# Performer attention block followed by an expert-choice mixture of experts

A Trainium2 kernel in Tile, and a series of changes to it. Each change is traced through the code, then its result is given.

The kernel first runs attention, an MLP and gating over eight batches of 512 tokens, storing normalised tokens and router scores in `xg`, and the running sum beside the residual in `acc`. It then selects 512 tokens per expert by a bitwise threshold search, turns the selections into row indices, and for each expert gathers rows and runs two matrix products; for every expert but the last it scatter-adds the weighted rows with GpSimd DMAs. Experts below `L0` add into `acc`; later ones that scatter add into `late`, which was filled with zeros, and `gather_sum`, `gather_late` and `sum_late` join both for the rows that the experts after `L0` chose. While the last three experts run, `load_z`, `S`, `A` and `X` normalise whole batches into `out`, and `put_rows` overwrites the late experts' rows. Tile slots order the reuse of SBUF and PSUM, and `behind` adds explicit waits between scatters, gathers and loads of one table.

## The inputs

The reference program's inputs, by name, type and shape:

~~~text
L0_attn_video: float32 [8, 512, 256]
L0_attn_Wq: float32 [256, 256]
L0_attn_bq: float32 [256]
L0_attn_Wk: float32 [256, 256]
L0_attn_bk: float32 [256]
L0_attn_Wv: float32 [256, 256]
L0_attn_bv: float32 [256]
L0_attn_Wo: float32 [256, 256]
L0_attn_bo: float32 [256]
L0_attn_proj: float32 [64, 16]
L0_attn_W1: float32 [1024, 256]
L0_attn_b1: float32 [1024]
L0_attn_W2: float32 [256, 1024]
L0_attn_b2: float32 [256]
L0_attn_g2: float32 [256]
L0_attn_be2: float32 [256]
L0_attn_g3: float32 [256]
L0_attn_be3: float32 [256]
L0_ffn_gate_w: float32 [8, 256]
L0_ffn_ln_w: float32 [256]
L0_ffn_ln_b: float32 [256]
L0_ffn_fc1s: float32 [8, 1024, 256]
L0_ffn_b1s: float32 [8, 1024]
L0_ffn_fc2s: float32 [8, 256, 1024]
L0_ffn_b2s: float32 [8, 256]
~~~

## The kernel

This version passes the check below. Parts that the changes do not touch are left out, as marked.

~~~python
from contextlib import ExitStack
import concourse.bass as bass
import concourse.tile as tile
from concourse import bass_isa, mybir
from concourse.bass import ts
from concourse.masks import make_identity
from concourse._compat import with_exitstack
F32 = mybir.dt.float32
BF = mybir.dt.bfloat16
I32 = mybir.dt.int32
AF = mybir.ActivationFunctionType
ALU = mybir.AluOpType
AX = mybir.AxisListType
PSUM = bass.MemoryType.PSUM
DRAM = bass.MemoryType.DRAM
BV, BO, B2, G2, BE2, G3, BE3 = range(7)
C_BQ, C_BK, C_B1, C_B1S, C_LNW, C_LNB = 0, 2, 4, 12, 76, 78
@with_exitstack
def performer_moe_kernel(
    ctx: ExitStack,
    tc: tile.TileContext,
    x_in: bass.AP,
# ... lines 23 to 36 left out
):
    nc = tc.nc
    P = 128
    T, D = x_in.shape
    NB, NT = 8, 4
    NC = T // P
    TB = NT * P
    KD = D // P
    H, DH, M = 16, 16, 64
    HC = H // KD
    FF = w1.shape[1]
    NF = FF // P
    E = gw.shape[1]
    CAP = T // E
    NJ = CAP // P
    XG = D + E + 1
    NORM = DH ** -0.25
    RATIO = M ** -0.5
    EPS_K = 1e-4
    LN_EPS = 1e-5
    const = ctx.enter_context(tc.tile_pool(name="const", bufs=1))
    small = ctx.enter_context(tc.tile_pool(name="small", bufs=4))
    dram = ctx.enter_context(tc.tile_pool(name="dram", bufs=1, space=DRAM))
    xg = dram.tile([T, XG], F32, name="xg")
    acc = dram.tile([T, 2 * D], F32, name="acc")
    late = dram.tile([T, D], F32, name="late")
    ident = const.tile([P, P], F32, name="ident")
    make_identity(nc, ident)
    mhalf = const.tile([P, NT], F32, name="mhalf")
    nc.gpsimd.memset(mhalf, -0.5)
    rows_sb = const.tile([P, 7, D], F32, name="rows_sb")
    cols_sb = const.tile([P, cols.shape[1]], F32, name="cols_sb")
    scores = const.tile([P, 2, NC // 2, E], F32, name="scores")
    sp = ctx.enter_context(tc.tile_pool(name="sp", bufs=1))
    mod_i = sp.tile([P, P], I32, name="mod_i")
    nc.gpsimd.iota(mod_i, pattern=[[-1, P]], base=P, channel_multiplier=1)
    nc.vector.tensor_scalar(mod_i, mod_i, E - 1, None, ALU.bitwise_and)
    same = sp.tile([P, P], BF, name="same")
    nc.vector.tensor_scalar(same, mod_i, 0.0, None, ALU.is_equal)
    before = sp.tile([P, P], BF, name="before")
    nc.gpsimd.affine_select(
# ... lines 78 to 80 left out
    ones_w = sp.tile([P, 2 * P], BF, name="ones_w")
    nc.gpsimd.memset(ones_w, 1.0)
    one_c = sp.tile([P, 1], F32, name="one_c")
    nc.gpsimd.memset(one_c, 1.0)
    pcol = sp.tile([P, 1], F32, name="pcol")
# ... lines 86 to 89 left out
    ccol = sp.tile([P, NC, NJ], BF, name="ccol")
    nc.gpsimd.iota(
        ccol, pattern=[[1, 2], [2, NC // 2], [0, NJ]], base=0, channel_multiplier=0,
        allow_small_or_imprecise_dtypes=True,
    )
    lane = sp.tile([P, P, NC], BF, name="lane")
# ... lines 96 to 99 left out
    jcol = sp.tile([P, NC, NJ], BF, name="jcol")
    nc.gpsimd.iota(
        jcol, pattern=[[0, NC], [1, NJ]], base=0, channel_multiplier=0,
        allow_small_or_imprecise_dtypes=True,
    )
    def row(i):
        return rows_sb[:, i, :]
    def row_n(i, n):
        return rows_sb[:, i : i + 1, :].to_broadcast([P, n, D])
    def ln_stats(src, n, tag):
        st = small.tile([P, n, 6], F32, tag="st", name=f"st_{tag}")
        mv = small.tile([P, n, 2], F32, tag="mv", name=f"mv_{tag}")
        rs = small.tile([P, n], F32, tag="rs", name=f"rs_{tag}")
        for i in range(n):
            nc.vector.bn_stats(st[:, i, :], src[:, i, 0:D])
            nc.vector.bn_aggr(mv[:, i, :], st[:, i, :])
        nc.gpsimd.tensor_scalar(rs, mv[:, :, 1], LN_EPS, None, ALU.add)
        nc.gpsimd.tensor_tensor(rs, rs, mhalf[:, :n], ALU.pow)
        return mv, rs
    def plain(dst, src, mv, rs, i):
        nc.vector.tensor_scalar(
            dst, src, mv[:, i, 0:1], rs[:, i : i + 1], ALU.subtract, ALU.mult
        )
    def affine(dst, src, mv, rs, i, gi, bi):
        nc.vector.scalar_tensor_tensor(
            dst, src, mv[:, i, 0:1], row(gi), ALU.subtract, ALU.mult
        )
        nc.vector.scalar_tensor_tensor(
            dst, dst, rs[:, i : i + 1], row(bi), ALU.mult, ALU.add
        )
    def shift(mv, rs, n, tag):
        nb = small.tile([P, n], F32, tag="nb", name=f"nb_{tag}")
        nc.vector.scalar_tensor_tensor(nb, mv[:, :, 0], -1.0, rs, ALU.mult, ALU.mult)
        return nb
    def on_scalar(dst, src, nb, rs, i):
        nc.scalar.activation(
            dst, src, AF.Identity, bias=nb[:, i : i + 1], scale=rs[:, i : i + 1]
        )
    def ln_scalar(dst, src, n, tag):
        mv, rs = ln_stats(src, n, tag)
        nb = shift(mv, rs, n, tag)
        for i in range(n):
            on_scalar(dst[:, i, :], src[:, i, :], nb, rs, i)
        return mv, rs
    def ln_plain(dst, src, n, tag):
        mv, rs = ln_stats(src, n, tag)
        for i in range(n):
            plain(dst[:, i, :], src[:, i, :], mv, rs, i)
        return mv, rs
    def ln_affine(dst, src, n, gi, bi, tag):
        mv, rs = ln_stats(src, n, tag)
        for i in range(n):
            affine(dst[:, i, :], src[:, i, :], mv, rs, i, gi, bi)
    def transposed(pool, dst, src, tag):
        for c in range(KD):
            pt = pool.tile([P, TB], F32, tag="mm", name=f"pt_{tag}_{c}")
            for t in range(NT):
                nc.tensor.transpose(pt[:, ts(t, P)], src[:, t, ts(c, P)], ident)
            nc.scalar.copy(dst[:, c, :], pt)
    with ExitStack() as attn:
        ps_px = attn.enter_context(tc.tile_pool(name="ps_px", bufs=2, space=PSUM))
        ps_mm = attn.enter_context(tc.tile_pool(name="ps_mm", bufs=3, space=PSUM))
        ps_sm = attn.enter_context(tc.tile_pool(name="ps_sm", bufs=1, space=PSUM))
        wp = attn.enter_context(tc.tile_pool(name="w", bufs=1))
        a2 = attn.enter_context(tc.tile_pool(name="a2", bufs=2))
        a1 = attn.enter_context(tc.tile_pool(name="a1", bufs=1))
        x0s = {}
        zero = wp.tile([P, NT, D], F32, name="zero")
        nc.gpsimd.memset(zero, 0.0)
        def load_x(b):
            x0 = a2.tile([P, NT, D], F32, tag="x0", name=f"x0_{b}", bufs=4)
            nc.sync.dma_start(
                x0, x_in[b * TB : (b + 1) * TB, :].rearrange("(t p) d -> p t d", p=P)
            )
            x0s[b] = x0
        wq_sb = wp.tile([P, KD, D], F32, name="wq_sb")
        wk_sb = wp.tile([P, KD, D], F32, name="wk_sb")
        wv_sb = wp.tile([P, KD, D], F32, name="wv_sb")
        wo_sb = wp.tile([P, KD, D], F32, name="wo_sb")
        w1_sb = wp.tile([P, KD, FF], F32, name="w1_sb")
        w2_sb = wp.tile([P, NF, D], F32, name="w2_sb")
        gw_sb = wp.tile([P, KD, E], F32, name="gw_sb")
        pj = wp.tile([P, HC, M], F32, name="pj")
        nc.gpsimd.memset(pj, 0.0)
        nc.sync.dma_start(wk_sb, wk.rearrange("(c p) o -> p c o", p=P))
        nc.sync.dma_start(wq_sb, wq.rearrange("(c p) o -> p c o", p=P))
        nc.scalar.dma_start(cols_sb, cols)
        for h in range(HC):
            nc.scalar.dma_start(pj[h * DH : (h + 1) * DH, h, :], projT)
        nc.vector.tensor_scalar(pj, pj, NORM, None, ALU.mult)
        nc.sync.dma_start(wv_sb, wv.rearrange("(c p) o -> p c o", p=P))
        nc.scalar.dma_start(
            rows_sb.rearrange("p r d -> p (r d)"),
            rows.rearrange("r d -> (r d)").partition_broadcast(P),
        )
        nc.sync.dma_start(wo_sb, wo.rearrange("(c p) o -> p c o", p=P))
        nc.sync.dma_start(w1_sb, w1.rearrange("(c p) o -> p c o", p=P))
        nc.sync.dma_start(w2_sb, w2.rearrange("(c p) o -> p c o", p=P))
        nc.scalar.dma_start(gw_sb, gw.rearrange("(c p) o -> p c o", p=P))
        hsel = wp.tile([P, HC], F32, name="hsel")
# ... lines 200 to 209 left out
        for i in range(2):
            va = wp.tile([P, NT, H, DH + 1], F32, name=f"v_aug{i}")
            nc.gpsimd.memset(va, 1.0)
            v_augs.append(va)
            cb = wp.tile([P, H // 2, 2, DH + 1], F32, name=f"ctxb{i}")
            nc.gpsimd.memset(cb, 0.0)
            ctxs.append(cb)
        def project(b, xnT, w_sb, col, tag):
            qT = a1.tile([P, KD, TB], F32, tag=f"{tag}T", name=f"{tag}T_{b}")
            sq = a1.tile([P, KD, TB], F32, tag="sq", name=f"sq{tag}_{b}")
            for c in range(KD):
                pq = ps_mm.tile([P, TB], F32, tag="mm", name=f"p{tag}_{b}_{c}")
# ... lines 222 to 230 left out
            pd = ps_sm.tile([P, NT, H], F32, tag="sm", name=f"pd{tag}_{b}")
# ... lines 232 to 237 left out
            diag = small.tile([P, NT, H], F32, tag=f"diag{tag}", name=f"diag{tag}_{b}", bufs=2)
            nc.vector.tensor_copy(diag, pd)
            return qT, diag
        HG = HC // 2
        def heads(t, g):
            return t.rearrange("p (c g i) m -> p g c i m", c=KD, g=2)[:, g, :, :, :]
        def head_cols(t, g):
            return t.rearrange("p (c g i) -> p g c i", c=KD, g=2)[:, g, :, :]
        def raw_features(qT, t, tag):
            pxs = ps_px.tile([P, 2, KD, HG, M], F32, tag="px", name=tag)
            for c in range(KD):
                for g in range(2):
                    gs = slice(g * 64, (g + 1) * 64)
                    nc.tensor.matmul(
                        pxs[:, g, c, :, :].rearrange("p h m -> p (h m)"),
                        qT[gs, c, ts(t, P)],
                        pj[gs, g * HG : (g + 1) * HG, :].rearrange("p h m -> p (h m)"),
                        start=True, stop=True,
                    )
            return pxs
        xns, r1s, hTs = {}, {}, {}
        def normalise(b):
            load_x(b)
            xn = a2.tile([P, NT, D], F32, tag="xn", name=f"xn_{b}")
            ln_plain(xn, x0s[b], NT, f"a{b}")
            xns[b] = xn
        def attention(b):
            v_aug, ctxb = v_augs[b % 2], ctxs[b % 2]
            xn = xns.pop(b)
            xnT = a1.tile([P, KD, TB], F32, tag="xnT", name=f"xnT_{b}")
# ... lines 268 to 274 left out
            kp = a1.tile([P, NT, H, M], F32, tag="kp", name=f"kp_{b}")
            mxk = small.tile([P, NT, H], F32, tag="mxk", name=f"mxk_{b}", bufs=2)
# ... lines 277 to 288 left out
            mxt = small.tile([P, H], F32, tag="mxt", name=f"mxt_{b}", bufs=2)
            nc.vector.tensor_reduce(mxt, mxk.rearrange("p t h -> p h t"), AX.X, ALU.max)
            mxa = small.tile([P, H], F32, tag="mxa", name=f"mxa_{b}", bufs=2)
            nc.gpsimd.partition_all_reduce(mxa, mxt, P, bass_isa.ReduceOp.max)
            nstab = small.tile([P, H], F32, tag="nstab", name=f"nstab_{b}", bufs=2)
            nc.vector.tensor_scalar(nstab, mxa, -1.0, None, ALU.mult)
            for t in range(NT):
                pv = ps_mm.tile([P, D], F32, tag="mm", name=f"pv_{b}_{t}")
# ... lines 297 to 308 left out
            pc = ps_sm.tile([P, H // 2, 2, DH + 1], F32, tag="sm", name=f"pc_{b}")
# ... lines 310 to 328 left out
            r1 = a2.tile([P, NT, D], F32, tag="r1", name=f"r1_{b}", bufs=3)
            r1s[b] = r1
            qds, qpTs, ats = {}, {}, {}
            def features(t):
                qd = a2.tile([P, H, M], F32, tag="qd", name=f"qd_{b}_{t}")
                pxs = raw_features(qT, t, f"pxq_{b}_{t}")
                for g in range(2):
                    sh = small.tile([P, KD, HG], F32, tag="sh", name=f"sh_{b}_{t}_{g}")
# ... lines 337 to 345 left out
            def turned(t):
                qd = qds.pop(t)
                qpT = a2.tile([P, H // 2, P], F32, tag="qpT", name=f"qpT_{b}_{t}")
                for g in range(2):
                    pt = ps_mm.tile([P, 4, P], F32, tag="mm", name=f"ptq_{b}_{t}_{g}")
# ... lines 351 to 362 left out
            def read(t):
                qpT = qpTs.pop(t)
                po = ps_sm.tile([P, H, DH + 1], F32, tag="sm", name=f"po_{b}_{t}")
# ... lines 366 to 372 left out
                rden = small.tile([P, H], F32, tag="rden", name=f"rden_{b}_{t}")
                nc.vector.reciprocal(rden, po[:, :, DH])
                at = a2.tile([P, H, DH], F32, tag="at", name=f"at_{b}_{t}")
# ... lines 376 to 379 left out
            def projected(t):
                at = ats.pop(t)
                pt = ps_mm.tile([P, KD, P], F32, tag="mm", name=f"pta_{b}_{t}")
# ... lines 383 to 388 left out
                atT = a2.tile([P, KD, P], F32, tag="atT", name=f"atT_{b}_{t}")
                nc.scalar.copy(atT, pt)
                pw = ps_mm.tile([P, D], F32, tag="mm", name=f"pw_{b}_{t}")
# ... lines 392 to 418 left out
        def mlp(b):
            r1 = r1s[b]
            ln_affine(r1, r1, NT, G2, BE2, f"b{b}")
            xaT = a1.tile([P, KD, TB], F32, tag="xaT", name=f"xaT_{b}")
# ... lines 423 to 425 left out
            hT = a1.tile([P, NF, TB], F32, tag="hT", name=f"hT_{b}")
            hTs[b] = hT
            for f in range(NF):
                ph = ps_mm.tile([P, TB], F32, tag="mm", name=f"ph_{b}_{f}")
# ... lines 430 to 437 left out
                yield
            if b == NB - 1:
                return
            for t in range(NT):
                pw = ps_mm.tile([P, D], F32, tag="mm", name=f"pm_{b}_{t}")
                for f in range(NF):
# ... lines 444 to 446 left out
                    )
                nc.vector.tensor_tensor(r1[:, t, :], pw, r1[:, t, :], ALU.add)
                yield
        def chosen_from(b, pl):
            lm = small.tile([P, NT], F32, tag="lm", name=f"lm_{b}")
            nc.vector.tensor_reduce(lm, pl, AX.X, ALU.max)
            ex = small.tile([P, NT, E], F32, tag="ex", name=f"ex_{b}")
            nc.vector.tensor_tensor(
# ... lines 455 to 457 left out
            es = small.tile([P, NT], F32, tag="es", name=f"es_{b}")
# ... lines 459 to 465 left out
            )
            return sb
        def rescale(b, mv, rs, n, t0, sg):
            v2 = small.tile([P, n], F32, tag="v2", name=f"v2_{b}_{t0}")
            nc.gpsimd.tensor_tensor(v2, rs, rs, ALU.mult)
            nc.gpsimd.tensor_tensor(v2, v2, mv[:, :, 1], ALU.mult)
            nc.gpsimd.tensor_scalar(v2, v2, LN_EPS, None, ALU.add)
            nc.gpsimd.tensor_tensor(sg[:, t0 : t0 + n, 0], v2, mhalf[:, :n], ALU.pow)
        def store_inputs(b, xf, sg, sb):
            nc.gpsimd.tensor_copy(
                sg[:, :, 1 : 1 + E].rearrange("p (c k) e -> p c k e", k=2), sb
            )
            rows_b = xg[b * TB : (b + 1) * TB, :].rearrange("(t p) d -> p t d", p=P)
            nc.sync.dma_start(rows_b[:, :, D:XG], sg)
        def store_tokens(b, xf):
            for table in (acc[:, 0:D], xg[:, 0:D]):
                nc.sync.dma_start(
                    table[b * TB : (b + 1) * TB, :].rearrange("(t p) d -> p t d", p=P), xf
                )
        def store_zeros(b):
            nc.sync.dma_start(
                late[b * TB : (b + 1) * TB, :].rearrange("(t p) d -> p t d", p=P), zero
            )
        def store_x1(b, x1b):
            nc.sync.dma_start(
                acc[b * TB : (b + 1) * TB, D:].rearrange("(t p) d -> p t d", p=P), x1b
            )
        def logits(xfT, pl, t):
            for c in range(KD):
                nc.tensor.matmul(
                    pl[:, t, :], xfT[:, c, ts(t, P)], gw_sb[:, c, :],
                    start=(c == 0), stop=(c == KD - 1),
                )
        def gate(b):
            x0, r1 = x0s.pop(b), r1s.pop(b)
            ln_affine(r1, r1, NT, G3, BE3, f"c{b}")
            store_zeros(b)
            if b == 0:
                store_zeros(NB - 1)
            yield
            ln_scalar(r1, r1, NT, f"d{b}")
            x1b = a1.tile([P, NT, D], F32, tag="x1", name=f"x1_{b}", bufs=2)
            nc.gpsimd.tensor_tensor(x1b, r1, x0, ALU.add)
            store_x1(b, x1b)
            yield
            xf = a1.tile([P, NT, D], F32, tag="xf", name=f"xf_{b}", bufs=2)
            sg = small.tile([P, NT, E + 1], F32, tag="sg", name=f"sg_{b}", bufs=2)
            mv, rs = ln_scalar(xf, x1b, NT, f"e{b}")
            rescale(b, mv, rs, NT, 0, sg)
            store_tokens(b, xf)
            yield
            xfT = a1.tile([P, KD, TB], F32, tag="xfT", name=f"xfT_{b}")
            transposed(ps_mm, xfT, xf, f"f{b}")
            pl = ps_sm.tile([P, NT, E], F32, tag="sm", name=f"pl_{b}")
            for t in range(NT):
                logits(xfT, pl, t)
            store_inputs(b, xf, sg, chosen_from(b, pl))
        def last(b):
            hT = hTs.pop(b)
            x0, r1 = x0s.pop(b), r1s.pop(b)
            x1b = a1.tile([P, NT, D], F32, tag="x1", name=f"x1_{b}", bufs=2)
            xf = a1.tile([P, NT, D], F32, tag="xf", name=f"xf_{b}", bufs=2)
            sg = small.tile([P, NT, E + 1], F32, tag="sg", name=f"sg_{b}", bufs=2)
            xfT = a1.tile([P, KD, TB], F32, tag="xfT", name=f"xfT_{b}")
            pl = ps_sm.tile([P, NT, E], F32, tag="sm", name=f"pl_{b}")
            pws, lns = {}, {}
            def product(t):
                pws[t] = ps_mm.tile([P, D], F32, tag="mm", name=f"pm_{b}_{t}")
                for f in range(NF):
                    nc.tensor.matmul(
                        pws[t], hT[:, f, ts(t, P)], w2_sb[:, f, :],
                        start=(f == 0), stop=(f == NF - 1),
                    )
            def first(t):
                tt = slice(t, t + 1)
                nc.vector.tensor_tensor(r1[:, t, :], pws.pop(t), r1[:, t, :], ALU.add)
                lns["c", t] = ln_stats(r1[:, tt, :], 1, f"c{b}_{t}")
            def second(t):
                tt = slice(t, t + 1)
                mv, rs = lns.pop(("c", t))
                affine(r1[:, t, :], r1[:, t, :], mv, rs, 0, G3, BE3)
                lns["d", t] = ln_stats(r1[:, tt, :], 1, f"d{b}_{t}")
            def third(t):
                mv, rs = lns.pop(("d", t))
                on_scalar(r1[:, t, :], r1[:, t, :], shift(mv, rs, 1, f"d{b}_{t}"), rs, 0)
            def fourth(t):
                tt = slice(t, t + 1)
                nc.vector.tensor_tensor(x1b[:, t, :], r1[:, t, :], x0[:, t, :], ALU.add)
                lns["e", t] = ln_stats(x1b[:, tt, :], 1, f"e{b}_{t}")
            def fifth(t):
                mv, rs = lns["e", t]
                on_scalar(xf[:, t, :], x1b[:, t, :], shift(mv, rs, 1, f"e{b}_{t}"), rs, 0)
                pt = ps_mm.tile([P, KD, P], F32, tag="mm", name=f"pt_f{b}_{t}")
                for c in range(KD):
                    nc.tensor.transpose(pt[:, c, :], xf[:, t, ts(c, P)], ident)
                nc.scalar.copy(xfT[:, :, ts(t, P)], pt)
                if t > 0:
                    logits(xfT, pl, t - 1)
# ... lines 564 to 595 left out
    rp = ctx.enter_context(tc.tile_pool(name="rp", bufs=1))
    ep = ctx.enter_context(tc.tile_pool(name="ep", bufs=2))
    ps_mm = ctx.enter_context(tc.tile_pool(name="ps_me", bufs=4, space=PSUM))
    ps_tr = ctx.enter_context(tc.tile_pool(name="ps_tr", bufs=2, space=PSUM))
    ps_sm = ctx.enter_context(tc.tile_pool(name="ps_se", bufs=2, space=PSUM))
    def load_expert(e):
        w1e = ep.tile([P, KD, FF], F32, tag="w1e", name=f"w1e_{e}")
        nc.sync.dma_start(w1e, f1[e].rearrange("(c p) o -> p c o", p=P))
        w2e = ep.tile([P, NF, D], F32, tag="w2e", name=f"w2e_{e}")
        nc.sync.dma_start(w2e, f2[e].rearrange("(c p) o -> p c o", p=P))
        return w1e, w2e
    W = 2 * P
    pT = ps_tr.tile([P, 2, P], F32, tag="tr", name="pT")
# ... lines 609 to 614 left out
    b2s_sb = rp.tile([P, E, D], F32, name="b2s_sb")
# ... lines 616 to 619 left out
    hb_i = rp.tile([P, W], I32, tag="kb", name="hb_i", bufs=2)
    nc.vector.tensor_scalar(hb_i, pTf.bitcast(I32), 15, None, ALU.logical_shift_right)
    kh = rp.tile([P, W], F32, tag="kh", name="kh")
    nc.vector.tensor_copy(kh, hb_i)
    kl = rp.tile([P, W], F32, name="kl")
    khs = rp.tile([P, W], F32, tag="kb", name="khs", bufs=2)
    def low_bits():
        lb_i = rp.tile([P, W], I32, tag="kb", name="lb_i", bufs=2)
        nc.vector.tensor_scalar(lb_i, pTf.bitcast(I32), 0x7FFF, None, ALU.bitwise_and)
        yield
        nc.vector.tensor_copy(kl, lb_i)
        yield
        nc.vector.tensor_scalar(khs, kh, 32768.0, None, ALU.mult)
        yield
    def largest(keys, tag, beside):
        u = one_c
        for i in range(15):
            scale = 2.0 ** -(14 if i == 0 else 15 - i)
            junk = rp.tile([P, W], BF, tag="junk", name=f"junk_{tag}{i}")
            cnt = small.tile([P, 1], BF, tag="cnt", name=f"cnt_{tag}{i}")
# ... lines 640 to 644 left out
            pt = ps_sm.tile([P, 1], F32, tag="sm", name=f"ptot_{tag}{i}")
            nc.tensor.matmul(pt, same, cnt, start=True, stop=True)
            eb = small.tile([P, 1], F32, tag="eb", name=f"eb_{tag}{i}")
# ... lines 648 to 651 left out
            un = small.tile([P, 1], F32, tag="un", name=f"un_{tag}{i}")
# ... lines 653 to 656 left out
    hs = small.tile([P, 1], F32, tag="hs", name="hs")
    nc.vector.tensor_scalar(hs, uh, -0.5, 32768.0, ALU.add, ALU.mult)
    kc = rp.tile([P, W], F32, tag="kh", name="kc")
    nc.vector.scalar_tensor_tensor(kc, khs, hs, kl, ALU.subtract, ALU.add)
    ul = largest(kc, "l", iter(()))
    tl_ = small.tile([P, 1], F32, tag="thl", name="thl")
    nc.vector.tensor_scalar(tl_, ul, -0.5, None, ALU.add)
    above = rp.tile([P, W], BF, name="above")
    nc.vector.tensor_scalar(above, kc, tl_, None, ALU.is_gt)
    at_thr = rp.tile([P, W], BF, name="at_thr")
    nc.vector.tensor_scalar(at_thr, kc, tl_, None, ALU.is_equal)
    rk = rp.tile([P, 2, W], F32, name="rk")
    nc.vector.tensor_tensor_scan(rk[:, 0, :], ones_w, above, 0.0, ALU.mult, ALU.add)
    nc.vector.tensor_tensor_scan(rk[:, 1, :], ones_w, at_thr, 0.0, ALU.mult, ALU.add)
    cn = small.tile([P, 2], BF, tag="cn", name="cn")
    nc.vector.tensor_copy(cn, rk[:, :, W - 1])
    po = ps_sm.tile([P, 2], F32, tag="sm", name="poff")
# ... lines 674 to 679 left out
    val = rp.tile([P, 2, P], F32, name="val")
# ... lines 681 to 683 left out
    pv = ps_tr.tile([P, 2, NC // 2, E], F32, tag="tr", name="pslot")
# ... lines 685 to 688 left out
    slot_i = rp.tile([P, E, NC], I32, name="slot_i")
# ... lines 690 to 693 left out
    hi_i = rp.tile([P, E, NC], I32, name="hi_i")
    nc.vector.tensor_scalar(hi_i, slot_i, 7, None, ALU.arith_shift_right)
    hi = rp.tile([P, E, NC], BF, name="hi")
    nc.vector.tensor_copy(hi, hi_i)
    lo_i = rp.tile([P, E, NC], I32, name="lo_i")
    nc.vector.tensor_scalar(lo_i, slot_i, P - 1, None, ALU.bitwise_and)
    lo = rp.tile([P, E, NC], BF, name="lo")
    nc.vector.tensor_copy(lo, lo_i)
    hots, idxs = {}, {}
    def mark(e, lo_e):
        num = ep.tile([P, NC, 2, NJ], BF, tag="num", name=f"num_{e}")
        nc.vector.tensor_tensor(
            num[:, :, 0, :], hi[:, e, :].unsqueeze(2).to_broadcast([P, NC, NJ]), jcol,
            ALU.is_equal,
        )
        nc.vector.tensor_tensor(num[:, :, 1, :], num[:, :, 0, :], ccol, ALU.mult)
        nc.vector.tensor_scalar(num[:, :, 0, :], num[:, :, 0, :], pcol, None, ALU.mult)
        hot = ep.tile([P, P, NC], BF, tag="hot", name=f"hot_{e}", bufs=1)
        for h in range(2):
# ... lines 713 to 718 left out
    def number(e):
        hot, num = hots.pop(e)
        pi = ps_sm.tile([P, 2, NJ], F32, tag="sm", name=f"pi_{e}")
        for q in range(NC):
# ... lines 723 to 727 left out
        tl = small.tile([P, NJ], F32, tag="tl", name=f"tl_{e}")
        nc.vector.tensor_scalar(tl, pi[:, 1, :], float(P), None, ALU.mult)
        idx = rp.tile([P, NJ], I32, name=f"idx_{e}")
        nc.vector.tensor_tensor(idx, pi[:, 0, :], tl, ALU.add)
        idxs[e] = idx
    def rows_of(dst, table, idx, j):
        this = nc.gpsimd.indirect_dma_start(
            out=dst, out_offset=None, in_=table[:, :],
            in_offset=bass.IndirectOffsetOnAxis(ap=idx[:, j : j + 1], axis=0),
            bounds_check=T - 1, oob_is_err=True,
        )
        behind(table, this)
    scattered = {}
    apart = rp.tile([1, 1], F32, name="apart")
    def scatter(table, e, j, src, op=None):
        kw = {} if op is None else {"compute_op": op}
        nc.gpsimd.memset(apart, 0.0)
        this = nc.gpsimd.indirect_dma_start(
            out=table[:, :],
            out_offset=bass.IndirectOffsetOnAxis(ap=idxs[e][:, j : j + 1], axis=0),
            in_=src, in_offset=None,
            bounds_check=T - 1, oob_is_err=True, **kw,
        )
        groups = scattered.setdefault(table.name, {})
        if e not in groups:
            behind(table, this)
        for other in groups.setdefault(e, []):
            tc.declare_no_dep(this.ins, other.ins, reason="different rows")
        groups[e].append(this)
        return this
    def behind(table, this):
        groups = scattered.get(table.name, {})
        for other in groups.get(max(groups, default=0), []):
            tc.add_manual_dep(
                this.ins, other.ins.name,
                mybir.DependencyInfo(mybir.DependencyClass.Sync, mybir.DependencyReason.DATA),
                reason="each tile of a scatter has rows of its own",
            )
    ys, yTs, ggs, zgs, zls, hTs, zs, lns, rows_o = {}, {}, {}, {}, {}, {}, {}, {}, {}
    L0 = E - 3
    def gather(e, js=range(NJ)):
        if e not in ys:
            ys[e] = ep.tile([P, NJ, XG], F32, tag="y", name=f"y_{e}")
        for j in js:
            rows_of(ys[e][:, j, :], xg, idxs[e], j)
    def gather_sum(e):
        zgs[e] = ep.tile([P, NJ, 2 * D], F32, tag="zg", name=f"zg_{e}", bufs=3)
        for j in range(NJ):
            rows_of(zgs[e][:, j, :], acc, idxs[e], j)
    def gather_late(e):
        zls[e] = ep.tile([P, NJ, D], F32, tag="zl", name=f"zl_{e}", bufs=1)
        for j in range(NJ):
            rows_of(zls[e][:, j, :], late, idxs[e], j)
    def sum_late(e):
        zg = zgs[e][:, :, 0:D]
        nc.vector.tensor_tensor(zg, zg, zls.pop(e), ALU.add)
    def normalised(e, js=range(NJ)):
        y = ys[e]
        for j in js:
            nc.vector.tensor_scalar(
                y[:, j, 0:D], y[:, j, 0:D], y[:, j, D : D + 1], None, ALU.mult
            )
    def keep_scores(e):
        ggs[e] = small.tile([P, NJ], F32, tag="gg", name=f"gg_{e}")
        nc.vector.tensor_copy(ggs[e], ys[e][:, :, D + 1 + e])
    def turn(e, js=range(NJ)):
        y = ys[e]
        if e not in yTs:
            yTs[e] = ep.tile([P, KD, CAP], F32, tag="yT", name=f"yT_{e}")
        w = len(js) * P
        for c in range(KD):
            pt = ps_tr.tile([P, w], F32, tag="tr", name=f"pt_y{e}_{c}_{js[0]}")
            for i, j in enumerate(js):
                nc.tensor.transpose(pt[:, ts(i, P)], y[:, j, ts(c, P)], ident)
            nc.scalar.activation(
                yTs[e][:, c, js[0] * P : js[0] * P + w], pt, AF.Identity,
                bias=cols_sb[:, C_LNB + c : C_LNB + c + 1],
                scale=cols_sb[:, C_LNW + c : C_LNW + c + 1],
            )
    def hidden(e, f, cols=slice(0, CAP)):
        if e not in hTs:
            hTs[e] = ep.tile([P, NF, CAP], F32, tag="hTe", name=f"hTe_{e}")
        w1e, yT = ws[e][0], yTs[e]
        ph = ps_mm.tile(
            [P, cols.stop - cols.start], F32, tag="mm", name=f"phe_{e}_{f}_{cols.start}"
# ... lines 813 to 818 left out
        nc.scalar.activation(
            hTs[e][:, f, cols], ph, AF.Gelu_apprx_tanh, bias=cols_sb[:, col : col + 1]
        )
    def weighted(e, j):
        if j == 0:
            rows_o[e] = ep.tile([P, NJ, D], F32, tag="o", name=f"o_{e}")
        o, w2e, hT, g = rows_o[e][:, j, :], ws[e][1], hTs[e], ggs[e][:, j : j + 1]
        pw = ps_mm.tile([P, D], F32, tag="mm", name=f"pwe_{e}_{j}")
        for f in range(NF):
            nc.tensor.matmul(
                pw, hT[:, f, ts(j, P)], w2e[:, f, :], start=(f == 0), stop=(f == NF - 1)
            )
        nc.scalar.activation(o, pw, AF.Copy, scale=g)
        nc.vector.scalar_tensor_tensor(o, b2s_sb[:, e, :], g, o, ALU.mult, ALU.add)
    def add_rows(e, j):
        scatter(acc if e < L0 else late, e, j, rows_o[e][:, j, :], ALU.add)
    def load_z(b):
        zs[b] = ep.tile([P, NT, 2 * D], F32, tag="z", name=f"z_{b}", bufs=3)
        this = nc.sync.dma_start(
            zs[b], acc[b * TB : (b + 1) * TB, :].rearrange("(t p) d -> p t d", p=P)
        )
        behind(acc, this)
    def S(b):
        lns[b] = ln_stats(zs[b], NT, f"z{b}")
    def A(b, ts_=range(NT)):
        if ts_[0] == 0:
            mv, rs = lns[b]
            lns[b] = shift(mv, rs, NT, f"z{b}"), rs
        z, (nb, rs) = zs[b], lns[b]
        for t in ts_:
            on_scalar(z[:, t, 0:D], z[:, t, 0:D], nb, rs, t)
    def X(b):
        z = zs.pop(b)
        nc.vector.tensor_tensor(z[:, :, 0:D], z[:, :, 0:D], z[:, :, D:], ALU.add)
        nc.sync.dma_start(
            out[b * TB : (b + 1) * TB, :].rearrange("(t p) d -> p t d", p=P), z[:, :, 0:D]
        )
    def sum_rows(e, j):
        zj = zgs[e][:, j, 0:D]
        nc.vector.tensor_tensor(zj, zj, rows_o[e][:, j, :], ALU.add)
    def SR(e):
        lns["r", e] = ln_stats(zgs[e], NJ, f"r{e}")
    def AR(e, js=range(NJ)):
        if js[0] == 0:
            mv, rs = lns["r", e]
            lns["r", e] = shift(mv, rs, NJ, f"r{e}"), rs
        z, (nb, rs) = zgs[e], lns["r", e]
        for j in js:
            on_scalar(z[:, j, 0:D], z[:, j, 0:D], nb, rs, j)
    def XR(e):
        z = zgs[e]
        nc.vector.tensor_tensor(z[:, :, 0:D], z[:, :, 0:D], z[:, :, D:], ALU.add)
    def finish_row(e, j):
        mv, rs = lns.pop(("r", e, j))
        zj = zgs[e][:, j, :]
        plain(zj[:, 0:D], zj[:, 0:D], mv, rs, 0)
        nc.vector.tensor_tensor(zj[:, 0:D], zj[:, 0:D], zj[:, D:], ALU.add)
    def put_rows(e, js=range(NJ)):
        for j in js:
            scatter(out, e, j, zgs[e][:, j, 0:D])
    mark(0, lo[:, 0, :])
    number(0)
    gather(0)
    lo1 = rp.tile([P, NC], BF, name="lo1")
    nc.gpsimd.tensor_copy(lo1, lo[:, 1, :])
    halves = (range(0, NJ // 2), range(NJ // 2, NJ))
    for js in halves:
        normalised(0, js)
# ... lines 887 to 889 left out
    beside = {}
    def at(e, f, fn, *args):
        beside.setdefault((e, f), []).append(lambda: fn(*args))
    at(0, 0, mark, 1, lo1)
    at(0, 3, number, 1)
    at(0, 4, gather, 1)
    at(0, 8, normalised, 1)
    at(0, 8, keep_scores, 1)
    for e in range(2, E):
        k = (e - 2) // 2 if e > 2 else 0
        at(k, 9 if e % 2 == 0 else 3, mark, e, lo[:, e, :])
        at(k, 10 if e % 2 == 0 else 6, number, e)
        at(e - 1, 0, gather, e)
        at(e - 1, 5, normalised, e)
        at(e - 1, 5, keep_scores, e)
    for e in range(1, E):
        at(e - 1, 9, turn, e)
        if e + 1 < E:
            at(e, 0, lambda e=e: ws.__setitem__(e + 1, load_expert(e + 1)))
    for e in range(L0, E):
        at(e, 1, gather_sum, e)
        if e > L0:
            at(e, 2, gather_late, e)
            at(e, 7, sum_late, e)
        for j in range(NJ):
            at(e, 8 + j, sum_rows, e, j)
    for b in range(3):
        at(L0, 1, load_z, b)
    a, b, c = L0, L0 + 1, L0 + 2
    plan = [
        (a, 6, S, 0), (a, 8, S, 1), (a, 9, A, 0), (a, 10, X, 0), (a, 10, load_z, 3),
# ... lines 921 to 930 left out
    for item in plan:
        at(*item)
    for e in range(E):
        if e == 0:
            for js in halves:
                for f in range(NF):
                    hidden(e, f, slice(js[0] * P, (js[-1] + 1) * P))
                    if js[0] > 0:
                        for fn in beside.get((e, f), []):
                            fn()
        else:
            for f in range(NF):
                hidden(e, f)
                for fn in beside.get((e, f), []):
                    fn()
        for j in range(NJ):
            weighted(e, j)
            if e < E - 1:
                add_rows(e, j)
            for fn in beside.get((e, 8 + j), []):
                fn()
            if e == E - 1:
                if j > 0:
                    finish_row(e, j - 1)
                    if j == NJ - 1:
                        put_rows(e, range(j))
                lns["r", e, j] = ln_stats(zgs[e][:, j : j + 1, :], 1, f"r{e}_{j}")
        ws.pop(e)
    finish_row(E - 1, NJ - 1)
    put_rows(E - 1, range(NJ - 1, NJ))
def kernel(**inputs):
    import numpy as np
# ... lines 963 to 965 left out
    def by_partition(v):
        return v.reshape(-1, 128).T
    arrays = {
        "x_in": a["attn_video"].reshape(-1, 256),
# ... lines 970 to 992 left out
    args = [
        nc.dram_tensor(k, v.shape, mybir.dt.from_np(v.dtype), kind="ExternalInput").ap()
        for k, v in arrays.items()
    ]
    args.append(
        nc.dram_tensor("out_0", arrays["in_x_in"].shape, F32, kind="ExternalOutput").ap()
# ... lines 999 to 1004 left out
~~~

## The check

Each version is built for the chip and then run in the instruction-level simulator with its race detector on. The run must end, and the outputs must be finite and agree with the reference within bounds. A version can fail by a data race (a PSUM bank conflict among them), a semaphore race, a deadlock, NaN or inf, wrong values, a read of memory that it has not written, or a refusal by the build. The simulator fills memory that was never written with NaN and refuses most reads of bytes that still belong to an earlier tile. Tile gives a tile its slot at its first write; tiles of one tag take their slots in the order in which the code first writes them, while other ready work may be reordered; a deadlock over slots is found when the kernel is built.

## Change 1, to the kernel above

~~~diff
--- before.py
+++ after.py
@@ -135,12 +135,6 @@
         nc.scalar.activation(
             dst, src, AF.Identity, bias=nb[:, i : i + 1], scale=rs[:, i : i + 1]
         )
-    def ln_scalar(dst, src, n, tag):
-        mv, rs = ln_stats(src, n, tag)
-        nb = shift(mv, rs, n, tag)
-        for i in range(n):
-            on_scalar(dst[:, i, :], src[:, i, :], nb, rs, i)
-        return mv, rs
     def ln_plain(dst, src, n, tag):
         mv, rs = ln_stats(src, n, tag)
         for i in range(n):
@@ -503,14 +497,14 @@
             if b == 0:
                 store_zeros(NB - 1)
             yield
-            ln_scalar(r1, r1, NT, f"d{b}")
+            ln_plain(r1, r1, NT, f"d{b}")
             x1b = a1.tile([P, NT, D], F32, tag="x1", name=f"x1_{b}", bufs=2)
             nc.gpsimd.tensor_tensor(x1b, r1, x0, ALU.add)
             store_x1(b, x1b)
             yield
             xf = a1.tile([P, NT, D], F32, tag="xf", name=f"xf_{b}", bufs=2)
             sg = small.tile([P, NT, E + 1], F32, tag="sg", name=f"sg_{b}", bufs=2)
-            mv, rs = ln_scalar(xf, x1b, NT, f"e{b}")
+            mv, rs = ln_plain(xf, x1b, NT, f"e{b}")
             rescale(b, mv, rs, NT, 0, sg)
             store_tokens(b, xf)
             yield
~~~

The change makes both `ln_scalar` calls in `gate` use `ln_plain`, so the Vector engine applies the normalisation, and deletes `ln_scalar`. Two things are to be checked: whether no remaining code calls `ln_scalar`, and whether `ln_plain`, run in place on `r1` and from `x1b` into `xf`, gives the same normalised values and returns the `mv` and `rs` that `rescale` needs.

Two printed lines call `ln_scalar`: `ln_scalar(r1, r1, NT, f"d{b}")` and `mv, rs = ln_scalar(xf, x1b, NT, f"e{b}")`, both in `gate`. The diff rewrites both. `normalise` already calls `ln_plain`, and the helpers of `last` call `on_scalar` and `shift`, which stay defined. No printed user of the deleted name remains.

`ln_plain` runs `ln_stats` over all four slices first, then `plain` per slice: `ALU.subtract` of `mv[:, i, 0:1]`, then `ALU.mult` by `rs[:, i : i + 1]`, which is (x − mean)·rs. The old path formed rs·x − mean·rs, equal up to rounding. In place on `r1`, source and destination patterns coincide exactly; the Trainium skill's page "VectorE: DVE Perf Modes" warns of partial overlap, and here each element returns to where it was read. `xf` and `x1b` are separate tiles.

`ln_plain` ends in `return mv, rs`, and `plain` only reads both. `rescale` follows directly, with no other `mv` or `rs` tile requested between, so it reads the statistics of `x1b`.

Verdict: it passes the check.

Result: the version passed the check.

## Change 2, to the kernel above

~~~diff
--- before.py
+++ after.py
@@ -499,11 +499,8 @@
         def gate(b):
             x0, r1 = x0s.pop(b), r1s.pop(b)
             ln_affine(r1, r1, NT, G3, BE3, f"c{b}")
-            store_zeros(b)
-            if b == 0:
-                store_zeros(NB - 1)
             yield
-            ln_scalar(r1, r1, NT, f"d{b}")
+            ln_plain(r1, r1, NT, f"d{b}")
             x1b = a1.tile([P, NT, D], F32, tag="x1", name=f"x1_{b}", bufs=2)
             nc.gpsimd.tensor_tensor(x1b, r1, x0, ALU.add)
             store_x1(b, x1b)
~~~

The change drops the `store_zeros` calls from `gate` and normalises `r1` with `ln_plain` instead of `ln_scalar`. Two things are to be checked: whether every row of `late` that `add_rows` accumulates into or `gather_late` reads has been written beforehand, and whether `ln_plain` run in place on `r1` yields the values that the sum into `x1b` expects.

`late` has two printed writers: `store_zeros`, which copies `zero` over 512 rows, and `scatter` with `ALU.add`. The diff deletes both calls of the first, so the zeros in `zero` reach no row. NF is 8, and the 64 columns from `C_B1S` = 12 to `C_LNW` = 76 make E = 8, so `L0` is 5. `add_rows(5, j)` then adds four tiles of 128 rows into `late`. Adding needs the old value, and that value is unwritten memory, so each of the 512 rows becomes NaN plus a number.

At `(6, 2)`, `gather_late(6)` fetches 128 rows of 256 floats per tile through `idxs[6]`. A row that expert 5 also chose holds NaN plus a term; any other row was never written. Every gathered element is NaN. On a chip the sums would start from whatever the DRAM held.

In `ln_plain(r1, r1, NT, f"d{b}")` all four slices have their statistics before the first `plain`, which forms (x − mean)·rs. The GpSimd add into `x1b` reads that result, so this place holds; NaN still enters through `zl`.

Verdict: it produces NaN or inf.

Result: the version produced NaN or inf.

~~~text
NonfiniteError: late_65 has 32768 nan elements, 100% of the runs that the gather moves
~~~

## Change 3, to the kernel above

~~~diff
--- before.py
+++ after.py
@@ -503,14 +503,14 @@
             if b == 0:
                 store_zeros(NB - 1)
             yield
-            ln_scalar(r1, r1, NT, f"d{b}")
+            ln_plain(r1, r1, NT, f"d{b}")
             x1b = a1.tile([P, NT, D], F32, tag="x1", name=f"x1_{b}", bufs=2)
             nc.gpsimd.tensor_tensor(x1b, r1, x0, ALU.add)
             store_x1(b, x1b)
             yield
             xf = a1.tile([P, NT, D], F32, tag="xf", name=f"xf_{b}", bufs=2)
             sg = small.tile([P, NT, E + 1], F32, tag="sg", name=f"sg_{b}", bufs=2)
-            mv, rs = ln_scalar(xf, x1b, NT, f"e{b}")
+            mv, rs = ln_plain(xf, x1b, NT, f"e{b}")
             rescale(b, mv, rs, NT, 0, sg)
             store_tokens(b, xf)
             yield
~~~

The change replaces both `ln_scalar` calls in `gate` with `ln_plain`, moving the normalisation of `r1` and `xf` from the Scalar to the Vector engine and leaving `ln_scalar` defined. Two things are to be checked: whether `ln_plain` returns the `mv` and `rs` that `rescale` needs while their slots still hold them, and whether its in-place pass over `r1` completes before `x1b` is formed.

`ln_stats` takes one `mv` tile of four mean and variance pairs and one `rs` tile of four factors from `small`, where these two tags have four slots each. `plain` reads both four times and writes neither, and `ln_plain` ends in `return mv, rs`. The next line is `rescale(b, mv, rs, NT, 0, sg)`, with no `yield` between, so no other generator requests an `mv` or `rs` tile before it. A slot is released only after every recorded access to its tile, and `rescale`'s reads of `rs` and `mv[:, :, 1]` are among them. The statistics are still there.

On `r1`, the `bn_stats` of all four slices precede the first `plain`, so no slice is overwritten before it is measured. Each `plain` writes (x − mean)·rs over the elements it read. The add `nc.gpsimd.tensor_tensor(x1b, r1, x0, ALU.add)` comes later in the code and reads all four slices of `r1`, so the tracked read-after-write dependency makes GpSimd wait for the four Vector writes. `x1b` is formed from finished values.

Verdict: it passes the check.

Result: the version passed the check.

## Change 4, on top of change 1

~~~diff
--- before.py
+++ after.py
@@ -59,7 +59,6 @@
     dram = ctx.enter_context(tc.tile_pool(name="dram", bufs=1, space=DRAM))
     xg = dram.tile([T, XG], F32, name="xg")
     acc = dram.tile([T, 2 * D], F32, name="acc")
-    late = dram.tile([T, D], F32, name="late")
     ident = const.tile([P, P], F32, name="ident")
     make_identity(nc, ident)
     mhalf = const.tile([P, NT], F32, name="mhalf")
@@ -158,8 +157,6 @@
         a2 = attn.enter_context(tc.tile_pool(name="a2", bufs=2))
         a1 = attn.enter_context(tc.tile_pool(name="a1", bufs=1))
         x0s = {}
-        zero = wp.tile([P, NT, D], F32, name="zero")
-        nc.gpsimd.memset(zero, 0.0)
         def load_x(b):
             x0 = a2.tile([P, NT, D], F32, tag="x0", name=f"x0_{b}", bufs=4)
             nc.sync.dma_start(
@@ -476,10 +473,6 @@
                 nc.sync.dma_start(
                     table[b * TB : (b + 1) * TB, :].rearrange("(t p) d -> p t d", p=P), xf
                 )
-        def store_zeros(b):
-            nc.sync.dma_start(
-                late[b * TB : (b + 1) * TB, :].rearrange("(t p) d -> p t d", p=P), zero
-            )
         def store_x1(b, x1b):
             nc.sync.dma_start(
                 acc[b * TB : (b + 1) * TB, D:].rearrange("(t p) d -> p t d", p=P), x1b
@@ -493,9 +486,6 @@
         def gate(b):
             x0, r1 = x0s.pop(b), r1s.pop(b)
             ln_affine(r1, r1, NT, G3, BE3, f"c{b}")
-            store_zeros(b)
-            if b == 0:
-                store_zeros(NB - 1)
             yield
             ln_plain(r1, r1, NT, f"d{b}")
             x1b = a1.tile([P, NT, D], F32, tag="x1", name=f"x1_{b}", bufs=2)
@@ -749,16 +739,17 @@
             tc.declare_no_dep(this.ins, other.ins, reason="different rows")
         groups[e].append(this)
         return this
-    def behind(table, this):
+    def behind(table, this, e=None):
         groups = scattered.get(table.name, {})
-        for other in groups.get(max(groups, default=0), []):
+        for other in groups.get(max(groups, default=0) if e is None else e, []):
             tc.add_manual_dep(
                 this.ins, other.ins.name,
                 mybir.DependencyInfo(mybir.DependencyClass.Sync, mybir.DependencyReason.DATA),
                 reason="each tile of a scatter has rows of its own",
             )
-    ys, yTs, ggs, zgs, zls, hTs, zs, lns, rows_o = {}, {}, {}, {}, {}, {}, {}, {}, {}
+    ys, yTs, ggs, zgs, hTs, zs, lns, rows_o = {}, {}, {}, {}, {}, {}, {}, {}
     L0 = E - 3
+    loads = []
     def gather(e, js=range(NJ)):
         if e not in ys:
             ys[e] = ep.tile([P, NJ, XG], F32, tag="y", name=f"y_{e}")
@@ -768,13 +759,6 @@
         zgs[e] = ep.tile([P, NJ, 2 * D], F32, tag="zg", name=f"zg_{e}", bufs=3)
         for j in range(NJ):
             rows_of(zgs[e][:, j, :], acc, idxs[e], j)
-    def gather_late(e):
-        zls[e] = ep.tile([P, NJ, D], F32, tag="zl", name=f"zl_{e}", bufs=1)
-        for j in range(NJ):
-            rows_of(zls[e][:, j, :], late, idxs[e], j)
-    def sum_late(e):
-        zg = zgs[e][:, :, 0:D]
-        nc.vector.tensor_tensor(zg, zg, zls.pop(e), ALU.add)
     def normalised(e, js=range(NJ)):
         y = ys[e]
         for j in js:
@@ -825,13 +809,23 @@
         nc.scalar.activation(o, pw, AF.Copy, scale=g)
         nc.vector.scalar_tensor_tensor(o, b2s_sb[:, e, :], g, o, ALU.mult, ALU.add)
     def add_rows(e, j):
-        scatter(acc if e < L0 else late, e, j, rows_o[e][:, j, :], ALU.add)
+        this = scatter(acc, e, j, rows_o[e][:, j, :], ALU.add)
+        for load in loads:
+            tc.declare_no_dep(
+                this.ins, load.ins, reason="what this adds to is written over in the result"
+            )
     def load_z(b):
         zs[b] = ep.tile([P, NT, 2 * D], F32, tag="z", name=f"z_{b}", bufs=3)
         this = nc.sync.dma_start(
             zs[b], acc[b * TB : (b + 1) * TB, :].rearrange("(t p) d -> p t d", p=P)
         )
-        behind(acc, this)
+        behind(acc, this, L0 - 1)
+        for e in range(L0, E):
+            for other in scattered[acc.name].get(e, []):
+                tc.declare_no_dep(
+                    this.ins, other.ins, reason="what that adds to is written over in the result"
+                )
+        loads.append(this)
     def S(b):
         lns[b] = ln_stats(zs[b], NT, f"z{b}")
     def A(b, ts_=range(NT)):
@@ -902,9 +896,6 @@
             at(e, 0, lambda e=e: ws.__setitem__(e + 1, load_expert(e + 1)))
     for e in range(L0, E):
         at(e, 1, gather_sum, e)
-        if e > L0:
-            at(e, 2, gather_late, e)
-            at(e, 7, sum_late, e)
         for j in range(NJ):
             at(e, 8 + j, sum_rows, e, j)
     for b in range(3):
~~~

The change removes `late` and its zero fill, sends every expert's `add_rows` into `acc`, and makes `behind` in `load_z` wait only for expert `L0 - 1`, keeping three `zg` buffers. Two things are to be checked: whether every row `load_z` may read while later experts add to it is overwritten in `out` by `put_rows`, and whether each `gather_sum` sees all earlier experts' additions to `acc`.

NF is 8 and the columns from `C_B1S` to `C_LNW` make E = 8, so `L0` is 5. `load_z(0)` to `load_z(2)` sit at `(5, 1)` and stand in `loads` when `add_rows(5, 0)` declares its scatter independent of all three. `put_rows` writes the rows `idxs[e]`, and `ln_stats` works row by row, so a half-added row spoils only itself; where `put_rows` follows the stores of `X`, that row is overwritten in `out`.

The accesses remain unordered. Load 1 reads 512 rows of `acc` on SP's queue, while expert 5 adds into 512 of all 4096 rows from GpSimd's. `S(1)`, first reader of `zs[1]`, is planned at `(a, 8, S, 1)`, behind `add_rows(5, 0)`, so waiting for `o` implies nothing about load 1. By the Trainium skill's "DMA: Bandwidth & Descriptors", only a completion semaphore orders two DMAs.

`rows_of` calls `behind(table, this)` with `e` as `None`, so `gather_sum` waits for the newest group: 4, 5, then 6. That holds, but the scatter's write races with `load_z(1)`'s read.

Verdict: it fails with a data race.

Result: the version failed with a data race.

~~~text
RaceCondition: Single-core race (core 0)
WRITE(acc_64) without proper synchronization with prior op READ(acc_64) that updates DMAHW1_49 to 160, but this WRITE only waited on DMAHW1_49 >= 144. Both are SDMA packets (numbered per (queue, engine) ring, over the whole run, in the order their producers registered them): prior is packets on HWDGE queue of SP (qSPDynamicHW) engines 0,1,2,3,4,5,6,7,8,9,10,11,12,13,14,15 (#62 on engine 0); current is packet #52 on SWDGE queue 0 (qPoolDynamic) engine 8: different DMA queues, and nothing but a waited semaphore orders packets across queues. Remedy: wait the earlier DMA's semaphore before issuing [cut]
[cut]
~~~
